# A change to a kernel

A Trainium2 kernel in raw Bass. Each change is traced through the code before it is run; then its result is given, and at the end why.

## The inputs

From the reference program:

~~~python
kernel_name = 'mk_perceiver_d1_seqx_r2_522e7c'
~~~

The reference program's inputs, by name, type and shape:

~~~text
x: float32 [1, 256, 512]
ctx_1024: float32 [1, 25088, 512]
L0_xattn_Wq: float32 [512, 512]
L0_xattn_Wk: float32 [512, 512]
L0_xattn_Wv: float32 [512, 512]
L0_xattn_gq: float32 [32]
L0_xattn_bq: float32 [32]
L0_xattn_gk: float32 [32]
L0_xattn_bk: float32 [32]
L0_xattn_Wp: float32 [512, 512]
L0_xattn_bp: float32 [512]
L0_attn_qkv_w: float32 [512, 1536]
L0_attn_qkv_b: float32 [1536]
L0_attn_out_w: float32 [512, 512]
L0_attn_out_b: float32 [512]
L0_ffn_ln_g: float32 [512]
L0_ffn_ln_b: float32 [512]
L0_ffn_router_w: float32 [512, 8]
L0_ffn_up_W: float32 [8, 512, 2048]
L0_ffn_up_b: float32 [8, 2048]
L0_ffn_down_W: float32 [8, 2048, 512]
L0_ffn_down_b: float32 [8, 512]
L0_ffn_spec0_W: float32 [2, 2048, 2048]
L0_ffn_spec0_b: float32 [2, 2048]
L0_ffn_ln0_g: float32 [2, 2048]
L0_ffn_ln0_b: float32 [2, 2048]
L0_ffn_spec1a_W: float32 [2, 2048, 1024]
L0_ffn_spec1a_b: float32 [2, 1024]
L0_ffn_spec1b_W: float32 [2, 1024, 2048]
L0_ffn_spec1b_b: float32 [2, 2048]
L0_ffn_ln1_g: float32 [2, 2048]
L0_ffn_ln1_b: float32 [2, 2048]
L0_ffn_spec2_W: float32 [2, 2048, 2048]
L0_ffn_spec2_b: float32 [2, 2048]
~~~

## The kernel

This version passes the check below. Parts that the changes do not touch are left out, as marked.

~~~python
from contextlib import ExitStack
import concourse.bass as bass
from concourse import mybir
TOK, C, H, D = 256, 512, 16, 32
NK = 25088
P = 128
TT, CT = TOK // P, C // P
KT = NK // P
HG = P // D
NG = H // HG
# ... lines 11 to 16 stand in the diff
LAYERS = [
    ("up0", "gelu", 4, "xn", "h1", 0),
    ("up1", "gelu", 4, "xn", "h2", 1),
    ("spec0", "norm", 16, "h1", "pre", 0),
    ("spec1a", "gelu", 16, "h2", "h1", 1),
    ("spec1b", "norm", 8, "h1", "pre", 1),
    ("down0", "down", 16, "h2", "y", 0),
    ("up2", "gelu", 4, "xn", "h1", 2),
    ("spec2", "gelu", 16, "h1", "h2", 2),
    ("down2", "down", 16, "h2", "y", 2),
    ("up3", "gelu", 4, "xn", "h2", 3),
# ... lines 28 to 36 left out
LAST_READER = {"up0": ("down1", 1), "up1": ("down3", 1), "spec1a": ("spec0", 0), "norm spec0": ("spec1a", 0),
               "up2": ("spec1b", 0), "spec2": ("down0", 0), "norm spec1b": ("spec2", 0), "up3": ("down2", 0)}
# ... lines 39 to 53 left out
CHUNK_BASE, FILL_BASE, EARLY_BASE, STAGE_BASE = {}, {}, {}, {}
# ... lines 55 to 62 left out
SOURCE = {"spec0": "up0", "spec1a": "up1", "spec1b": "spec1a", "spec2": "up2",
          "down0": "spec0", "down1": "spec1b", "down2": "spec2", "down3": "up3"}
COLS, BIAS_COLS = {}, 0
# ... lines 66 to 72 left out
def perceiver_block(nc, a, out, NKT=KT):
    f32, f32r = mybir.dt.float32, mybir.dt.float32r
    ALU, ACT, AX = mybir.AluOpType, mybir.ActivationFunctionType, mybir.AxisListType.X
    nq = (NKT - 4) // UNROLL
    life = ExitStack()
    with life:
        def sb(name, shape, dt=f32, scope=life):
            return scope.enter_context(nc.sbuf_tensor(name, shape, dt))
        def ps(name, shape, scope):
            return scope.enter_context(nc.psum_tensor(name, shape, f32))
# ... lines 83 to 85 left out
        def once(name):
            if name not in named:
                named[name] = sem(name)
            return named[name]
# ... lines 90 to 104 left out
        for i in range(WR):
            if i == WR // 2:
                late_slots = ExitStack()
                qkv_w = sb("qkv_w", [P, CT, 3 * C], f32, late_slots)
                wp = sb("wp", [P, CT, C], f32, late_slots)
# ... lines 110 to 114 left out
        xn = sb("x_norm", [P, TT, C])
        ident = sb("ident", [P, P])
        neg_half = sb("neg_half", [P, 1])
        stat = sb("stat", [P, 4, 32])
        row_stat = sb("row_stat", [P, TT, 6])
        row_mean = sb("row_mean", [P, TT, 2])
# ... lines 121 to 124 left out
        rows = sb("bias_rows", [P, 5, C], f32, early)
        out_w = sb("out_w", [P, CT, C], f32, early)
        lnv = sb("ln_rows", [P, 2, C], f32, early)
        attn = ExitStack()
        raw = [sb(f"ctx_raw{i}", [P, CT, P], f32, attn) for i in range(4)]
        ctx_hi = [sb(f"ctx_hi{i}", [P, CT, P], f32r, attn) for i in range(2)]
        ctx_lo = [sb(f"ctx_lo{i}", [P, CT, P], f32r, attn) for i in range(2)]
        wk_hi = sb("wk_hi", [P, CT, C], f32r, attn)
        wk_lo = sb("wk_lo", [P, CT, C], f32r, attn)
        wv_hi = sb("wv_hi", [P, CT, C], f32r, attn)
        wv_lo = sb("wv_lo", [P, CT, C], f32r, attn)
        q_hi = sb("q_hi", [P, NG, TOK], f32r, attn)
        q_lo = sb("q_lo", [P, NG, TOK], f32r, attn)
        k_c = sb("k_centred", [P, H, D], f32, attn)
        k_sq = sb("k_sq", [P, H, D], f32, attn)
        k_var = sb("k_var", [P, 3, H], f32, attn)
        k_eps = sb("k_eps", [P, 1], f32, attn)
        k_n = sb("k_n", [P, H, D], f32, attn)
        kt_hi = [sb(f"kt_hi{i}", [P, NG, P], f32r, attn) for i in range(2)]
        kt_lo = [sb(f"kt_lo{i}", [P, NG, P], f32r, attn) for i in range(2)]
        v_sb = [sb(f"v_sb{i}", [P, C], f32, attn) for i in range(4)]
        probs = [early_probs, [sb(f"odd_probs{i}", [P, HG, 2, TOK], f32, attn) for i in range(2)]]
        zeros = probs[1][1][:, 0].rearrange("p j t -> p (j t)")
        psum_a = ExitStack()
        o_ps = ps("o_ps", [P, NG, TOK], psum_a)
        kv_ps = ps("kv_ps", [P, 2, C], psum_a)
        s_ps = ps("s_ps", [P, HG, 2, TOK], psum_a)
# ... lines 152 to 173 stand in the diff
        pre = sb("pre", [P, FT, TOK], f32, ffn)
        stage = [sb(f"stage{i}", [P, TOK], f32, ffn) for i in range(4)]
        sq = [sb(f"sq{i}", [P, 4, TOK], f32, ffn) for i in range(2)]
        sq_total = sb("sq_total", [P, 4, TOK], f32, ffn)
        hid["xn"] = (sb("xn_hi", [P, CT, TOK], f32r, ffn), sb("xn_lo", [P, CT, TOK], f32r, ffn))
        gate_t = sb("gate_t", [E, TOK], f32, ffn)
        mean_w = sb("mean_w", [P, P], f32, ffn)
# ... lines 181 to 186 left out
        y_ps = ps("y_ps", [P, TT, C], psum_f)
        f_ps = ps("f_ps", [P, 4, 512], psum_f)
        m_ps = ps("m_ps", [P, 2, 512], psum_f)
# ... lines 190 to 193 left out
        nx_t, nx = pre[:, 0:CT], as_rows(pre[:, 8:12])
        q_turned_in = s_ps[:, 0:2].rearrange("p a b t -> p (a b) t")
        k_dram = [nc.dram_tensor(f"k_dram{i}", (P, HG, C // HG), f32).ap() for i in range(2)]
# ... lines 197 to 207 left out
        s_made, probs_made, av_made = sem("s_made"), sem("probs_made"), sem("av_made")
        v_copied = sem("v_copied")
        w_in = [sem(f"w_in{i}") for i in range(RAW)]
        w_hi_made, w_lo_made, w_used = sem("w_hi_made"), sem("w_lo_made"), sem("w_used")
# ... lines 212 to 221 left out
        def wait(eng, s, v):
            if not isinstance(v, int) or v > 0:
                eng.wait_ge(s, v)
# ... lines 225 to 238 left out
        def per_row(ap2, n):
            return ap2.unsqueeze(2).to_broadcast([ap2.shape[0], ap2.shape[1], n])
        def repeat(ap2, n):
            return ap2.unsqueeze(1).to_broadcast([ap2.shape[0], n, ap2.shape[1]])
# ... lines 243 to 262 left out
        def _(sp):
            for name, dst in (("x", x), ("wq", wq), ("wk", wk), ("wv", wv), ("head_vecs", head_vecs)):
                sp.dma_start(dst[:], a[name]).then_inc(once(name + "_in"), 16)
            def load_ctx(it, r):
                wait(sp, ctx_lo_made, n_of(it, r, 1, -3))
# ... lines 268 to 275 left out
            for name, dst in (("bias_rows", rows), ("out_w", out_w), ("ln_rows", lnv),
                              ("router_w", router_w), ("down_b", down_b), ("bias_cols", vec)):
                sp.dma_start(dst[:], a[name]).then_inc(once(name + "_in"), 16)
            sp.wait_ge(once("q_parts_made"), 1)
            for name, dst in (("wp", wp), ("qkv_w", qkv_w)):
                sp.dma_start(dst[:], a[name]).then_inc(once(name + "_in"), 16)
            def put_keys(it, r):
                sp.wait_ge(k_blocked, n_of(it, r, 1, 1))
                for b in range(HG):
                    sp.dma_start(k_dram[r % 2][:, b].rearrange("(q d) n -> d q n", q=HG),
                                 k_blocks[r % 2][b * D:(b + 1) * D]).then_inc(k_put[r % 2], 16)
            def get_keys(it, r):
                sp.wait_ge(k_put[r % 2], moved(it, r, HG))
# ... lines 289 to 308 left out
        def _(pool):
            g = nc.gpsimd
            own, count = sem("pool_own"), [0]
            def link(ins):
                count[0] += 1
                ins.then_inc(own, 1)
                pool.wait_ge(own, count[0])
            def deviations(n, tag):
                pool.wait_ge(once(tag + "_var"), 1)
                g.tensor_tensor(stat[:, 2, 0:n], stat[:, 3, 0:n], neg_half[:].to_broadcast([P, n]),
                                ALU.pow).then_inc(once(tag + "_dev"), 1)
# ... lines 320 to 322 left out
            link(g.affine_select(out=ident[:], in_=ident[:], compare_op=ALU.not_equal, fill=1.0,
                                 base=0, pattern=[[-1, P]], channel_multiplier=1))
            c3 = centre[:].rearrange("p (b d) -> p b d", b=HG)
            link(g.memset(centre[:], -1.0 / D))
            link(g.affine_select(out=c3, in_=c3, compare_op=ALU.is_ge, fill=0.0, base=0,
                                 pattern=[[-D, HG], [0, D]], channel_multiplier=1))
            link(g.affine_select(out=c3, in_=c3, compare_op=ALU.is_ge, fill=0.0, base=D - 1,
                                 pattern=[[D, HG], [0, D]], channel_multiplier=-1))
            g.tensor_tensor(centre[:], centre[:], ident[:], ALU.add).then_inc(once("consts"), 1)
# ... lines 332 to 334 left out
            def low_part(it, r):
                pool.wait_ge(ctx_hi_made, n_of(it, r, 1, 1))
                wait(pool, v_made, n_of(it, r, 1, -1))
                g.tensor_tensor(ctx_lo[r % 2][:], raw[r % 4][:], ctx_hi[r % 2][:].bitcast(f32),
                                ALU.subtract).then_inc(ctx_lo_made, 1)
            def deviation(it, r):
                pool.wait_ge(k_sum_made, n_of(it, r, 1, 1))
                g.tensor_tensor(k_var[:, 1], k_var[:, 0], k_eps[:].to_broadcast([P, H]), ALU.add)\
                    .then_inc(k_var_made, 1)
                pool.wait_ge(k_var_made, n_of(it, r, 1, 1))
                wait(pool, k_normed, n_of(it, r))
                g.tensor_tensor(k_var[:, 2], k_var[:, 1], neg_half[:].to_broadcast([P, H]), ALU.pow)\
# ... lines 347 to 353 left out
            deviations(TT * H, "q")
            deviation(0, 0)
            step(0, 1)
            step(0, 2)
            step(0, 3)
            with pool.Fori(0, nq - 1) as it:
                for r in range(4, 8):
                    step(it, r)
            for r in range(4, 8):
                step(nq - 1, r, last=(r == 7))
# ... lines 364 to 386 stand in the diff
            def sigmoid(it, r, half):
                act.wait_ge(s_made, n_of(it, r, 2, half + 1))
                wait(act, av_made, n_of(it, r, 2, half - 1))
                s.activation(probs[r % 2][half][:], s_ps[:], ACT.Sigmoid).then_inc(probs_made, 1)
            def square(it, r):
                act.wait_ge(k_made, n_of(it, r, 1, 1))
                wait(act, k_sum_made, n_of(it, r))
                s.activation(k_sq[:].rearrange("p h d -> p (h d)"), kv_ps[:, 0], ACT.Square,
                             scale=float(D) ** -0.5).then_inc(k_sq_made, 1)
                wait(act, k_normed, n_of(it, r))
                s.activation(k_c[:].rearrange("p h d -> p (h d)"), kv_ps[:, 0], ACT.Copy)\
# ... lines 398 to 407 left out
            two_tiles(0, 2)
            with act.Fori(0, nq) as it:
                two_tiles(it, 4)
                two_tiles(it, 6)
            for half in range(2):
                sigmoid(nq, 2, half)
# ... lines 414 to 420 stand in the diff
                s.activation(w_hi[i][:], w_raw[i % RAW][:], ACT.Copy).then_inc(w_hi_made, 1)
# ... lines 422 to 430 stand in the diff
            def column(key, half, q, per_q, more):
                first, per = COLS[key]
                i = at(half, per, q, per_q, first + more)
                return vec[:, i:i + 1] if isinstance(i, int) else vec[:, bass.ds(i, 1)]
            def wait_free(half, writer):
                reader, back = LAST_READER[writer]
                if half >= back:
                    act.wait_ge(w_used, (half - back) * CHUNKS_HALF + CHUNK_BASE[reader] + CHUNKS[reader] + 4)
            def apply(half, norm, n):
                k0 = NORMS.index(norm)
                act.wait_ge(scaled, half * 8 + 4 * k0 + n // 4 + 1)
                act.wait_ge(h_made, half * TILES_HALF + STAGE_BASE[norm] + n + 1)
                if n == 0:
                    wait_free(half, "norm " + norm)
                targets = [stage[n % 4][:], hid[NORM_OUT[norm]][0][:, n]]
                for dst in targets[:1] if vector_high(norm, n) else targets:
                    ins = s.activation(dst, pre[:, n], ACT.Gelu if k0 == 0 else ACT.Identity,
# ... lines 448 to 450 left out
            def squares(half, norm):
                k0 = NORMS.index(norm)
# ... lines 453 to 457 left out
            for half in range(HALVES):
                for name, kind, kt, src, dst, e in LAYERS:
                    per = OUT_TILES[name] // CHUNKS[name]
                    if half == 0 and name == "spec0":
                        act.wait_ge(once("logits_less_max"), 1)
                        s.activation(rt[:, 1], rt[:, 0], ACT.Exp).then_inc(once("router_exp"), 1)
                    if kind == "gelu":
                        wait_free(half, name)
                    for q in quads(act, name, kt):
                        for i in range(4):
# ... lines 468 to 494 left out
                            step, norm = hook(name, q, i)
# ... lines 496 to 498 left out
        def _(dve):
            v = nc.vector
            own, count = sem("dve_own"), [0]
            def link(ins):
                count[0] += 1
                ins.then_inc(own, 1)
                dve.wait_ge(own, count[0])
                return ins
            def low(half, q, base, i):
                dve.wait_ge(w_hi_made, at(half, CHUNKS_HALF, q, 4, base + i + 1))
                v.tensor_tensor(w_lo[i][:], w_raw[i % RAW][:], w_hi[i][:].bitcast(f32), ALU.subtract)\
                    .then_inc(w_lo_made, 1)
            def row_stats(src, tag):
# ... lines 512 to 514 left out
                v.tensor_scalar(stat[:, 3, 0:TT], row_mean[:, :, 1], 1e-5, None, ALU.add)\
                    .then_inc(once(tag + "_var"), 1)
                dve.wait_ge(once(tag + "_dev"), 1)
            def layernorm_rows(dst, src, tag):
                row_stats(src, tag)
                for i in range(TT):
                    v.tensor_scalar(dst[:, i], src[:, i], row_mean[:, i, 0:1], stat[:, 2, i:i + 1],
                                    ALU.subtract, ALU.mult).then_inc(once(tag + "n_made"), 1)
            def layernorm(dst, src, cen, sqr, eps, tag, meanwhile):
# ... lines 524 to 527 left out
                dve.sem_inc(once(tag + "_read"), 1)
                link(v.tensor_tensor(sqr, cen, cen, ALU.mult))
                link(v.tensor_reduce(stat[:, 1, 0:n], sqr, AX, ALU.add))
                v.tensor_scalar(stat[:, 3, 0:n], stat[:, 1, 0:n], 1.0 / w, eps, ALU.mult, ALU.add)\
                    .then_inc(once(tag + "_var"), 1)
                meanwhile()
                dve.wait_ge(once(tag + "_dev"), 1)
                link(v.tensor_tensor(dst, cen, per_row(stat[:, 2, 0:n], w), ALU.mult))
            def high_part(it, r):
# ... lines 537 to 542 left out
                wait(dve, v_made, n_of(it, r, 1, -1))
                v.tensor_copy(ctx_hi[r % 2][:], raw[r % 4][:]).then_inc(ctx_hi_made, 1)
            def split_keys(it, r):
                dve.wait_ge(k_moved[r % 2], moved(it, r))
                wait(dve, s_made, n_of(it, r, 2, -2))
# ... lines 548 to 551 left out
                v.tensor_tensor(lo, rows_, hi.bitcast(f32), ALU.subtract).then_inc(kt_lo_made, 1)
            def copy_values(it, r):
                dve.wait_ge(v_made, n_of(it, r, 1, 1))
                wait(dve, av_made, n_of(it, r, 2, -4))
                v.tensor_copy(v_sb[r % 4][:], kv_ps[:, 1]).then_inc(v_copied, 1)
            def sum_squares(it, r):
                dve.wait_ge(k_sq_made, n_of(it, r, 1, 1))
                v.tensor_reduce(k_var[:, 0], k_sq[:], AX, ALU.add).then_inc(k_sum_made, 1)
            def normalise(it, r):
                dve.wait_ge(k_kept, n_of(it, r, 1, 1))
                dve.wait_ge(k_dev_made, n_of(it, r, 1, 1))
                wait(dve, k_blocked, n_of(it, r))
# ... lines 564 to 566 left out
                wait(dve, kt_lo_made, n_of(it, r, 1, -1))
                v.transpose(k_blocks[r % 2][:].rearrange("p q (g k) -> p q g k", g=NG),
                            k_n[:].rearrange("p (g q) d -> p q g d", g=NG)).then_inc(k_blocked, 1)
# ... lines 570 to 588 left out
            v.tensor_copy(x_t[:], o_ps[:]).then_inc(once("x_t_made"), 1)
# ... lines 590 to 594 left out
            dve.sem_inc(once("wk_split"), 1)
# ... lines 596 to 603 left out
            gq, bq, gk, bk = (repeat(head_vecs[:, i], TT * H) for i in range(4))
            link(v.tensor_tensor(qn, qn, gq, ALU.mult))
            link(v.tensor_tensor(qn, qn, bq, ALU.add))
            link(v.tensor_scalar(big[0][:], big[0][:], float(D) ** -0.5, None, ALU.mult))
            link(v.tensor_tensor(tmp, qn, bk, ALU.mult))
            link(v.tensor_reduce(stat[:, 0, 0:TT * H], tmp, AX, ALU.add))
            link(v.tensor_tensor(qn, qn, gk, ALU.mult))
            link(v.tensor_tensor(tmp[:, :, 0:D - 1], qn[:, :, 0:D - 1],
                                 qn[:, :, D - 1:D].to_broadcast([P, TT * H, D - 1]), ALU.subtract))
            v.tensor_copy(tmp[:, :, D - 1], stat[:, 0, 0:TT * H]).then_inc(once("q_rows_made"), 1)
            dve.wait_ge(once("q_turned"), 1)
            link(v.tensor_copy(q_hi[:], q_turned_in))
            v.tensor_tensor(q_lo[:], q_turned_in, q_hi[:].bitcast(f32), ALU.subtract)\
# ... lines 617 to 621 left out
            split_keys(0, 0)
            normalise(0, 1)
            copy_values(0, 1)
            two_tiles(0, 2)
            with dve.Fori(0, nq - 1) as it:
                two_tiles(it, 4)
                two_tiles(it, 6)
# ... lines 629 to 698 stand in the diff
                rows_ = slice(i * P, (i + 1) * P)
                dve.wait_ge(once("nx_turned"), i + 1)
                link(v.tensor_copy(xn_hi[:, :, rows_], turned[i]))
                v.tensor_tensor(xn_lo[:, :, rows_], turned[i], xn_hi[:, :, rows_].bitcast(f32),
                                ALU.subtract).then_inc(once("xn_split"), 1)
# ... lines 704 to 713 stand in the diff
                lg = m_ps[:, 0, 0:TT * E].rearrange("p (t e) -> p t e", t=TT)
                link(v.tensor_reduce(rt[:, 2, :, 0], lg, AX, ALU.max))
                v.tensor_tensor(rt[:, 0], lg, per_row(rt[:, 2, :, 0], E), ALU.subtract)\
                    .then_inc(once("logits_less_max"), 1)
            def router_gates():
                dve.wait_ge(once("router_exp"), 1)
                link(v.tensor_reduce(rt[:, 2, :, 0], rt[:, 1], AX, ALU.add))
                link(v.reciprocal(rt[:, 2, :, 1], rt[:, 2, :, 0]))
                link(v.tensor_tensor(rt[:, 3], rt[:, 1], per_row(rt[:, 2, :, 1], E), ALU.mult))
                dve.wait_ge(once("router_consts"), 1)
                shape = [P, TT, E, E]
                mine = rt[:, 3].unsqueeze(3).to_broadcast(shape)
                others = rt[:, 3].unsqueeze(2).to_broadcast(shape)
                link(v.tensor_tensor(cmp[0][:], others, mine, ALU.is_gt))
                link(v.tensor_tensor(cmp[1][:], others, mine, ALU.is_equal))
                link(v.tensor_tensor(cmp[1][:], cmp[1][:], lower[:].unsqueeze(1).to_broadcast(shape), ALU.mult))
                link(v.tensor_tensor(cmp[0][:], cmp[0][:], cmp[1][:], ALU.add))
                link(v.tensor_reduce(rt[:, 4], cmp[0][:], AX, ALU.add))
                link(v.tensor_scalar(rt[:, 4], rt[:, 4], 2.0, None, ALU.is_lt))
                link(v.tensor_tensor(rt[:, 5], rt[:, 4], rt[:, 3], ALU.mult))
                link(v.tensor_reduce(rt[:, 2, :, 0], rt[:, 5], AX, ALU.add))
                link(v.reciprocal(rt[:, 2, :, 1], rt[:, 2, :, 0]))
                v.tensor_tensor(rt[:, 5], rt[:, 5], per_row(rt[:, 2, :, 1], E), ALU.mult)\
                    .then_inc(once("gates"), 1)
            def low_tile(half, q, per_q, name, dst, n):
# ... lines 739 to 742 left out
                v.tensor_tensor(lo, stage[n % 4][:], hi.bitcast(f32), ALU.subtract).then_inc(h_made, 1)
            def low_applied(half, norm, n):
                dve.wait_ge(applied, half * (2 * FT) + FT * NORMS.index(norm) + n + 1)
# ... lines 746 to 748 left out
                v.tensor_tensor(lo, stage[n % 4][:], hi.bitcast(f32), ALU.subtract).then_inc(h_made, 1)
            def normalisation(half, step, norm):
                k0 = NORMS.index(norm) if norm else 0
                var, root, scratch = moment[:, 1], moment[:, 2], moment[:, 3]
                if step == "mean":
# ... lines 754 to 756 left out
                    for k in range(4):
                        part = pre[:, 4 * k:4 * k + 4]
# ... lines 759 to 786 left out
                if step == "scale":
                    for k in range(4):
                        part = pre[:, 4 * k:4 * k + 4]
                        v.tensor_tensor(part, part, repeat(root, 4), ALU.mult).then_inc(scaled, 1)
# ... lines 791 to 797 left out
            def add_expert(half, name, e, i):
# ... lines 799 to 804 left out
                v.scalar_tensor_tensor(x[:, i], y_ps[:, i], rt[:, 5, i, (E // 2) * half + e:(E // 2) * half + e + 1],
                                       x[:, i], ALU.mult, ALU.add).then_inc(y_read, 1)
            def router_step(name, q, i):
# ... lines 808 to 810 left out
                if (name, q, i) == ("spec1b", 1, 0):
                    dve.wait_ge(once("x_with_rows"), 1)
                    for t in range(TT):
                        dve.wait_ge(y_made, t + 1)
                        v.tensor_tensor(x[:, t], x[:, t], y_ps[:, t], ALU.add).then_inc(y_read, 1)
# ... lines 816 to 843 left out
        def _(pe):
            t = nc.tensor
            def turn_rows(dst, src_rows, made, turned):
                for i in range(TT):
                    pe.wait_ge(once(made), i + 1)
                    for c in range(CT):
                        ins = t.transpose(dst(c, i), src_rows[:, i, c * P:(c + 1) * P], ident[:])
                    ins.then_inc(once(turned), 1)
            pe.wait_ge(once("consts"), 1)
            pe.wait_ge(once("wk_in"), 16)
            for c in range(CT):
                for b in range(CT):
                    dst = s_ps[:, c, b // 2, (b % 2) * P:(b % 2 + 1) * P]
# ... lines 857 to 866 left out
            def project(it, r, which, c, n):
                hi, lo = ((wk_hi, wk_lo), (wv_hi, wv_lo))[which]
                left, right = ((ctx_hi, hi), (ctx_lo, hi), (ctx_hi, lo))[n]
                ins = t.matmul(kv_ps[:, which], left[r % 2][:, c], right[:, c],
                               start=(c == 0 and n == 0), stop=(c == CT - 1 and n == 2))
                if c == CT - 1 and n == 2:
                    ins.then_inc((k_made, v_made)[which], 1)
            def projection(it, r, first, last):
                for m in range(first, last):
                    if m == 0:
                        pe.wait_ge(ctx_lo_made, n_of(it, r, 1, 1))
                        wait(pe, k_kept, n_of(it, r))
                    if m == 12:
                        wait(pe, v_copied, n_of(it, r))
                    project(it, r, m // 12, m % 12 // 3, m % 3)
            def scores(it, r, half):
                pe.wait_ge(kt_lo_made, n_of(it, r, 1, 1))
                wait(pe, probs_made, n_of(it, r, 2, half))
                hi, lo = kt_hi[r % 2], kt_lo[r % 2]
                for j in range(2):
                    grp = 2 * half + j
                    for n, (k, q) in enumerate(((hi, q_hi), (hi, q_lo), (lo, q_hi))):
                        for h in range(HG):
                            own = slice(D * h, D * h + D)
# ... lines 891 to 893 left out
            def attend(it, r, half):
                pe.wait_ge(probs_made, n_of(it, r, 2, half + 1))
                pe.wait_ge(v_copied, n_of(it, r, 1, 1))
                for j in range(2):
                    grp = 2 * half + j
                    for h in range(HG):
                        first = P * grp + D * h
                        ins = t.matmul(o_ps[D * h:D * h + D, grp], v_sb[r % 4][:, first:first + D],
                                       probs[r % 2][half][:, h, j], start=False, stop=False, skip_group_check=True)
                ins.then_inc(av_made, 1)
# ... lines 904 to 919 left out
            ins.then_inc(av_made, 2)
# ... lines 921 to 924 left out
            for grp in range(NG):
                for i in range(TT):
                    ins = t.transpose(q_turned_in[:, grp, i * P:(i + 1) * P],
                                      big[1][:, i, grp * P:(grp + 1) * P], ident[:])
            ins.then_inc(once("q_turned"), 1)
            pe.wait_ge(once("q_parts_made"), 1)
            pe.sem_inc(w_used, 2)
# ... lines 932 to 936 left out
            scores(nq, 2, 0)
            for tile in (0, 1):
                for half in range(2):
                    attend(nq, tile, half)
            scores(nq, 2, 1)
            scores(nq, 3, 0)
            for half in range(2):
                attend(nq, 2, half)
# ... lines 945 to 1009 stand in the diff
                    pe.wait_ge(once("nx_t_made"), TT)
                    pe.wait_ge(once("router_w_in"), 16)
                    for t_ in range(TT):
                        for c in range(CT):
                            ins = t.matmul(m_ps[:, 0, t_ * E:(t_ + 1) * E], nx_t[:, c, t_ * P:(t_ + 1) * P],
                                           router_w[:, c], start=(c == 0), stop=(c == CT - 1))
                    ins.then_inc(once("logits"), 1)
                if (name, q, i) == ("spec1a", 1, 3):
                    pe.wait_ge(once("gates"), 1)
                    pe.wait_ge(mean_copied, 1)
                    for t_ in range(TT):
                        ins = t.transpose(m_ps[0:E, 0, TOK + t_ * P:TOK + (t_ + 1) * P], rt[:, 5, t_], ident[:])
# ... lines 1022 to 1028 left out
            def moments(half, step, norm):
                k0 = NORMS.index(norm) if norm else 0
# ... lines 1031 to 1040 left out
            for half in range(HALVES):
                for name, kind, kt, src, dst, e in LAYERS:
# ... lines 1043 to 1046 left out
                    def source(k):
                        if src != "xn":
                            made = STAGE_BASE[SOURCE[name]] + k + 1 + 4
                            pe.wait_ge(h_made, half * TILES_HALF + made)
                    for q in quads(pe, name, kt):
                        for i in range(4):
# ... lines 1053 to 1068 left out
                            for j in range(per):
# ... lines 1070 to 1073 left out
                                cols = slice(j * P, (j + 1) * P)
# ... lines 1075 to 1107 left out
        for name, kind, kt, src, dst, e in LAYERS:
# ... lines 1109 to 1143 left out
~~~

## The check

Each version is built for the chip and then run in the instruction-level simulator with its race detector on. The run must end, and the outputs must be finite and agree with the reference within bounds. A version can fail by a data race, a semaphore race, a deadlock, NaN or inf, wrong values, a read of memory that it has not written, or a refusal by the build. The simulator fills memory that was never written with NaN and refuses most reads of bytes that still belong to an earlier tile. The race detector takes semaphore waits and drains, with what follows from them, as order. Queue order serves between TensorE's matmuls and transposes, except in the row-tile case below; on another engine it does not order a compute instruction's write after an earlier compute instruction's read, whatever the distance. It also counts as data races, when nothing orders them, two engines on one PSUM bank and 32-partition quadrant, reads included; two matmuls from different row tiles of one tiling mode into one bank and quadrant; and two Pool instructions in which different Q7 cores both read or both write the same 16 partitions, the cores being counted from each operand's start partition. A wait on an engine's compute instruction covers its earlier compute instructions. Most reads of SBUF or PSUM bytes last written under another tensor's name are refused, padding included.

## Change 1, to the kernel above

~~~diff
--- before.py
+++ after.py
@@ -11,6 +11,7 @@
 F, E, HALVES = 2048, 8, 2
 FT = F // P
 UNROLL = 4
+Q, K, V = 0, 1, 2
 CHUNK = 2048
 WR = 4
 RAW = 2
@@ -152,22 +153,27 @@
         psum_a.close()
         attn.close()
         mid = ExitStack()
+        qkv = sb("qkv", [P, TT, 3 * C], f32, mid)
+        qk_t = sb("qk_t", [P, 2, NG, TOK], f32, mid)
+        first_scores = sb("first_scores", [P, HG, NG, P], f32, mid)
+        later_scores = sb("later_scores", [P, HG, NG, P], f32, mid)
+        mid_t = sb("mid_t", [P, CT, TOK], f32, mid)
+        causal = sb("causal", [P, P], f32, mid)
+        ones = sb("ones", [P, P], f32, mid)
+        norm = sb("norm", [P, TT, H], f32, mid)
         o_t = sb("o_t", [P, NG, TOK], f32, mid)
-        qkv = sb("qkv", [P, TT, 3 * C], f32, mid)
         qk_min = sb("qk_min", [P, TT, 2 * C], f32, mid)
-        qk_max = sb("qk_max", [P, TT, 2 * C], f32, mid)
-        ones = sb("ones", [P, D], f32, mid)
-        qk_t = sb("qk_t", [P, 2, NG, TOK], f32, mid)
-        mid_t = sb("mid_t", [P, CT, TOK], f32, mid)
-        causal = sb("causal", [P, TOK + P], f32, mid)
-        masked = [sb(f"masked{i}", [P, TOK + P], f32, mid) for i in range(8)]
-        lin_norm = sb("lin_norm", [P, CT, TOK], f32, mid)
+        qk_new = sb("qk_new", [P, TT, 2 * C], f32, mid)
         mid.close()
         early.close()
         psum_m = ExitStack()
-        pm = ps("pm", [P, 4, 512], psum_m)
-        po = ps("po", [P, 4, 512], psum_m)
+        mid_ps = ps("mid_ps", [P, 8, 512], psum_m)
         psum_m.close()
+        cross_bank, x1_bank, key_sum_bank = (2, 3), ((4, 5), (6, 7)), (4, 5)
+        piece_bank = {(0, K): 0, (0, Q): 1, (0, V): 6, (1, K): 7, (1, Q): 2, (1, V): 3}
+        turned_bank = {(0, K): 0, (0, Q): 1, (1, K): 7, (1, Q): 2}
+        old_bank, new_bank = (0, 1, 4, 6), (2, 3, 5, 7)
+        first_values_bank, later_values_bank, self_bank = 5, (4, 0), (6, 7)
         ffn = ExitStack()
         hid = {n: (sb(f"{n}_hi", [P, FT, TOK], f32r, ffn), sb(f"{n}_lo", [P, FT, TOK], f32r, ffn))
                for n in ("h1", "h2")}
@@ -364,23 +370,28 @@
             pool.wait_ge(once("xn_made"), TT)
             pool.wait_ge(once("bias_rows_in"), 16)
             g.tensor_tensor(x[:], x[:], repeat(rows[:, 0], TT), ALU.add).then_inc(once("x_offset"), 1)
-            pool.wait_ge(once("attention_done"), 2)
+            pool.wait_ge(once("o_low"), 1)
+            pool.wait_ge(once("o_high"), 1)
             link(g.memset(causal[:], 1.0))
-            for first, n in ((0, TOK), (TOK, P)):
-                link(g.affine_select(out=causal[:, first:first + n], in_=causal[:, first:first + n],
-                                     compare_op=ALU.is_ge, fill=0.0, base=0, pattern=[[1, n]],
-                                     channel_multiplier=-1))
+            link(g.affine_select(out=causal[:], in_=causal[:], compare_op=ALU.is_ge, fill=0.0, base=0,
+                                 pattern=[[1, P]], channel_multiplier=-1))
             g.memset(ones[:], 1.0).then_inc(once("mid_consts"), 1)
-            deviations(TT, "x1")
+            def half_deviations(tag, first, n):
+                for i in range(TT):
+                    pool.wait_ge(once(tag + "_var"), i + 1)
+                    cols = slice(first + n * i, first + n * (i + 1))
+                    g.tensor_tensor(stat[:, 2, cols], stat[:, 3, cols], neg_half[:].to_broadcast([P, n]),
+                                    ALU.pow).then_inc(once(tag + "_dev"), 1)
+            half_deviations("x1", 0, 1)
             pool.wait_ge(once("x1n_made"), TT)
             g.tensor_tensor(x[:], x[:], repeat(rows[:, 1], TT), ALU.add).then_inc(once("x1_offset"), 1)
-            pool.wait_ge(once("x2_made"), TT)
+            pool.wait_ge(once("x2_made"), 1)
             link(g.memset(mean_w[:], 1.0 / F))
             link(g.memset(lower[:], 1.0))
             g.affine_select(out=lower[:], in_=lower[:], compare_op=ALU.is_ge, fill=0.0, base=-1,
                             pattern=[[1, E], [-1, E]], channel_multiplier=0)\
                 .then_inc(once("router_consts"), 1)
-            deviations(2 * TT, "x2")
+            half_deviations("x2", 4, 2)
         @block.scalar
         def _(act):
             s = nc.scalar
@@ -414,7 +425,7 @@
             for half in range(2):
                 sigmoid(nq, 3, half)
             act.wait_ge(av_made, 2 * (NKT + 1))
-            s.activation(o_t[:, 2:4], o_ps[:, 2:4], ACT.Copy).then_inc(once("attention_done"), 1)
+            s.activation(o_t[:, 2:4], o_ps[:, 2:4], ACT.Copy).then_inc(once("o_high"), 1)
             def high(half, q, base, i):
                 act.wait_ge(w_in[i % RAW], at(half, 8 * CHUNKS_HALF, q, 32, 8 * base + 16 * (i // 2 + 1)))
                 act.wait_ge(w_used, at(half, CHUNKS_HALF, q, 4, base + i + 1))
@@ -422,9 +433,39 @@
             high(0, 0, 0, 0)
             high(0, 0, 0, 1)
             for i in range(TT):
-                act.wait_ge(once("qk_min_made"), i + 1)
-                s.activation(qk_min[:, i], qk_min[:, i], ACT.Exp).then_inc(once("qk_exp"), 1)
+                act.wait_ge(once("x1n_turned"), i + 1)
+                s.activation(mid_t[:, 2:4, i * P:(i + 1) * P],
+                             mid_ps[:, x1_bank[i][1], 0:2 * P].rearrange("p (c t) -> p c t", c=2),
+                             ACT.Copy).then_inc(once("x1_t_high"), 1)
+            def exponential(i, which):
+                act.wait_ge(once("qk_min_made"), 2 * i + (1 if which == K else 2))
+                part = qk_min[:, i, which * C:(which + 1) * C]
+                s.activation(part, part, ACT.Exp).then_inc(once("qk_exp"), 1)
+            def copy_turned(i, which):
+                act.wait_ge(once("qk_turned"), 2 * i + (1 if which == K else 2))
+                s.activation(qk_t[:, which, :, i * P:(i + 1) * P],
+                             mid_ps[:, turned_bank[i, which]].rearrange("p (g t) -> p g t", g=NG),
+                             ACT.Copy).then_inc(once("qk_t_made"), 1)
+            for i in range(TT):
+                exponential(i, K)
+                exponential(i, Q)
+            copy_turned(0, K)
+            copy_turned(0, Q)
             high(0, 0, 0, 2)
+            copy_turned(1, K)
+            copy_turned(1, Q)
+            act.wait_ge(once("first_values"), 1)
+            s.activation(mid_t[:, :, 0:P], mid_ps[:, first_values_bank].rearrange("p (c t) -> p c t", c=CT),
+                         ACT.Copy).then_inc(once("first_values_t"), 1)
+            act.wait_ge(once("old_scores"), 1)
+            for h in (3, 2, 0, 1):
+                s.activation(first_scores[:, h], mid_ps[:, old_bank[h]].rearrange("p (g t) -> p g t", g=NG),
+                             ACT.Copy).then_inc(once("old_copied"), 1)
+            for j in range(2):
+                act.wait_ge(once("later_values"), j + 1)
+                s.activation(mid_t[:, 2 * j:2 * j + 2, P:TOK],
+                             mid_ps[:, later_values_bank[j], 0:TOK].rearrange("p (c t) -> p c t", c=2),
+                             ACT.Copy).then_inc(once("later_values_t"), 1)
             high(0, 0, 0, 3)
             act.sem_inc(f_read, 4)
             act.wait_ge(once("bias_cols_in"), 16)
@@ -629,70 +670,85 @@
             two_tiles(nq - 1, 4)
             two_tiles(nq - 1, 6)
             split_keys(nq, 3)
-            dve.wait_ge(av_made, 2 * (NKT + 1))
-            v.tensor_copy(o_t[:, 0:2], o_ps[:, 0:2]).then_inc(once("attention_done"), 1)
+            dve.wait_ge(av_made, 2 * (NKT + 1) - 1)
+            v.tensor_copy(o_t[:, 0:2], o_ps[:, 0:2]).then_inc(once("o_low"), 1)
             dve.wait_ge(once("x_offset"), 1)
             for i in range(TT):
                 dve.wait_ge(once("cross_made"), i + 1)
-                link(v.tensor_tensor(x[:, i], x[:, i], pm[:, i], ALU.add))
-            layernorm_rows(xn, x, "x1")
+                link(v.tensor_tensor(x[:, i], x[:, i], mid_ps[:, cross_bank[i]], ALU.add))
+                link(v.bn_stats(row_stat[:, i], x[:, i]))
+                link(v.bn_aggr(row_mean[:, i], row_stat[:, i]))
+                v.tensor_scalar(stat[:, 3, i:i + 1], row_mean[:, i, 1:2], 1e-5, None, ALU.add)\
+                    .then_inc(once("x1_var"), 1)
+            for i in range(TT):
+                dve.wait_ge(once("x1_dev"), i + 1)
+                v.tensor_scalar(xn[:, i], x[:, i], row_mean[:, i, 0:1], stat[:, 2, i:i + 1],
+                                ALU.subtract, ALU.mult).then_inc(once("x1n_made"), 1)
             for i in range(TT):
                 dve.wait_ge(once("x1n_turned"), i + 1)
-                v.tensor_copy(mid_t[:, :, i * P:(i + 1) * P],
-                              po[:, i].rearrange("p (c t) -> p c t", c=CT)).then_inc(once("x1_t_made"), 1)
+                v.tensor_copy(mid_t[:, 0:2, i * P:(i + 1) * P],
+                              mid_ps[:, x1_bank[i][0], 0:2 * P].rearrange("p (c t) -> p c t", c=2))\
+                    .then_inc(once("x1_t_low"), 1)
+            def with_bias(i, which, n):
+                dve.wait_ge(once("piece_made"), n)
+                return v.tensor_tensor(qkv[:, i, which * C:(which + 1) * C], mid_ps[:, piece_bank[i, which]],
+                                       rows[:, 2 + which], ALU.add)
+            def feature(i, which):
+                n = 3 * i + (1 if which == K else 2)
+                part = slice(which * C, (which + 1) * C)
+                link(with_bias(i, which, n))
+                v.tensor_scalar(qk_min[:, i, part], qkv[:, i, part], 0.0, None, ALU.min)\
+                    .then_inc(once("qk_min_made"), 1)
+                dve.wait_ge(once("qk_exp"), 2 * i + (1 if which == K else 2))
+                return v.scalar_tensor_tensor(qk_new[:, i, part], qkv[:, i, part], 0.0, qk_min[:, i, part],
+                                              ALU.max, ALU.add)
+            def normalise_queries(i):
+                by_head = [t[:, i, 0:C].rearrange("p (h d) -> p h d", h=H) for t in (qk_min, qk_new)]
+                dve.wait_ge(once("key_sums"), i + 1)
+                link(v.tensor_tensor(qk_min[:, i, 0:C], mid_ps[:, key_sum_bank[i]], qk_new[:, i, 0:C], ALU.mult))
+                link(v.tensor_reduce(norm[:, i], by_head[0], AX, ALU.add))
+                link(v.tensor_scalar(norm[:, i], norm[:, i], 1e-6, None, ALU.add))
+                link(v.reciprocal(norm[:, i], norm[:, i]))
+                v.tensor_tensor(by_head[1], by_head[1], per_row(norm[:, i], D), ALU.mult)\
+                    .then_inc(once("queries_made"), 1)
             low(0, 0, 0, 0)
-            low(0, 0, 0, 1)
             for i in range(TT):
-                dve.wait_ge(once("qkv_made"), i + 1)
-                link(v.tensor_tensor(qkv[:, i], pm[:, 0:3].rearrange("p a b -> p (a b)"),
-                                     rows[:, 2:5].rearrange("p a b -> p (a b)"), ALU.add))
-                dve.sem_inc(once("qkv_copied"), 1)
-                v.tensor_scalar(qk_min[:, i], qkv[:, i, 0:2 * C], 0.0, None, ALU.min)\
-                    .then_inc(once("qk_min_made"), 1)
-                link(v.tensor_scalar(qk_max[:, i], qkv[:, i, 0:2 * C], 0.0, None, ALU.max))
-                dve.wait_ge(once("qk_exp"), i + 1)
-                v.tensor_tensor(qk_max[:, i], qk_max[:, i], qk_min[:, i], ALU.add)\
-                    .then_inc(once("qk_made"), 1)
-            for i in range(TT):
-                dve.wait_ge(once("qk_turned"), i + 1)
-                for k in range(2):
-                    v.tensor_copy(qk_t[:, k, :, i * P:(i + 1) * P],
-                                  po[:, 2 * i + k].rearrange("p (g t) -> p g t", g=NG))\
-                        .then_inc(once("qk_t_made"), 1)
+                feature(i, K).then_inc(once("keys_made"), 1)
+                link(feature(i, Q))
+                if i == 0:
+                    with_bias(i, V, 3).then_inc(once("values_made"), 1)
+                normalise_queries(i)
+                if i == 0:
+                    low(0, 0, 0, 1)
+            with_bias(1, V, 6).then_inc(once("values_made"), 1)
             dve.wait_ge(once("mid_consts"), 1)
-            for h in range(H):
-                dve.wait_ge(once("lin_scores"), h + 1)
-                wait(dve, once("lin_used"), h // HG - 1)
-                v.tensor_tensor(masked[h % 8][:], pm[:, h % 4, 0:TOK + P], causal[:], ALU.mult)\
-                    .then_inc(once("lin_masked"), 1)
-            for grp in range(NG):
-                dve.wait_ge(once("lin_used"), grp + 1)
-                values, weights = po[:, grp, 0:TOK], po[:, grp, TOK:2 * TOK]
-                link(v.tensor_scalar(lin_norm[:, grp], weights, 1e-6, None, ALU.add))
-                link(v.reciprocal(lin_norm[:, grp], lin_norm[:, grp]))
-                v.tensor_tensor(mid_t[:, grp], values, lin_norm[:, grp], ALU.mult)\
-                    .then_inc(once("lin_t_made"), 1)
-            low(0, 0, 0, 2)
-            low(0, 0, 0, 3)
+            dve.wait_ge(once("first_scores"), 1)
+            for h in range(HG):
+                v.tensor_tensor(first_scores[:, h], mid_ps[:, old_bank[h]].rearrange("p (g t) -> p g t", g=NG),
+                                repeat(causal[:], NG), ALU.mult).then_inc(once("first_masked"), 1)
+            dve.wait_ge(once("new_scores"), 1)
+            for h in range(HG):
+                v.tensor_tensor(later_scores[:, h], mid_ps[:, new_bank[h]].rearrange("p (g t) -> p g t", g=NG),
+                                repeat(causal[:], NG), ALU.mult).then_inc(once("later_masked"), 1)
             dve.wait_ge(once("x1_offset"), 1)
+            dve.wait_ge(once("ln_rows_in"), 16)
             for i in range(TT):
                 dve.wait_ge(once("self_made"), i + 1)
-                v.tensor_tensor(x[:, i], x[:, i], pm[:, 2 + i], ALU.add).then_inc(once("x2_made"), 1)
-            dve.wait_ge(once("x2_made"), TT)
-            for i in range(TT):
+                link(v.tensor_tensor(x[:, i], x[:, i], mid_ps[:, self_bank[i]], ALU.add))
+                dve.sem_inc(once("x2_made"), 1)
                 link(v.bn_stats(row_stat[:, i], x[:, i]))
                 link(v.bn_aggr(row_mean[:, i], row_stat[:, i]))
-            v.tensor_scalar(stat[:, 3, 0:TT], row_mean[:, :, 1], 1.0 + 1e-5, 1e-10, ALU.mult, ALU.add)
-            v.tensor_scalar(stat[:, 3, TT:2 * TT], row_mean[:, :, 1], 1e-5, None, ALU.add)\
-                .then_inc(once("x2_var"), 1)
-            dve.wait_ge(once("ln_rows_in"), 16)
-            for i in range(TT):
+                v.tensor_scalar(stat[:, 3, 4 + 2 * i:5 + 2 * i], row_mean[:, i, 1:2], 1.0 + 1e-5, 1e-10,
+                                ALU.mult, ALU.add)
+                v.tensor_scalar(stat[:, 3, 5 + 2 * i:6 + 2 * i], row_mean[:, i, 1:2], 1e-5, None, ALU.add)\
+                    .then_inc(once("x2_var"), 1)
                 link(v.scalar_tensor_tensor(nx[:, i], x[:, i], row_mean[:, i, 0:1], lnv[:, 0],
                                             ALU.subtract, ALU.mult))
-            dve.wait_ge(once("x2_dev"), 1)
-            for i in range(TT):
-                v.scalar_tensor_tensor(nx[:, i], nx[:, i], stat[:, 2, i:i + 1], lnv[:, 1],
+                dve.wait_ge(once("x2_dev"), i + 1)
+                v.scalar_tensor_tensor(nx[:, i], nx[:, i], stat[:, 2, 4 + 2 * i:5 + 2 * i], lnv[:, 1],
                                        ALU.mult, ALU.add).then_inc(once("nx_made"), 1)
+                if i == 0:
+                    low(0, 0, 0, 2)
             turned = [y_ps[:, i].rearrange("p (c t) -> p c t", c=CT) for i in range(TT)]
             xn_hi, xn_lo = hid["xn"]
             for i in range(TT):
@@ -704,10 +760,11 @@
             for i in range(TT):
                 v.tensor_copy(nx_t[:, :, i * P:(i + 1) * P], turned[i]).then_inc(once("nx_t_made"), 1)
             for i in range(TT):
-                v.tensor_scalar(xn[:, i], x[:, i], row_mean[:, i, 0:1], stat[:, 2, TT + i:TT + i + 1],
+                v.tensor_scalar(xn[:, i], x[:, i], row_mean[:, i, 0:1], stat[:, 2, 5 + 2 * i:6 + 2 * i],
                                 ALU.subtract, ALU.mult).then_inc(once("xn_rows_made"), 1)
             dve.wait_ge(once("xn_rows_made"), TT)
             v.tensor_tensor(x[:], x[:], xn[:], ALU.add).then_inc(once("x_with_rows"), 1)
+            low(0, 0, 0, 3)
             dve.sem_inc(h_made, 4)
             def router_logits():
                 dve.wait_ge(once("logits"), 1)
@@ -945,65 +1002,99 @@
             scores(nq, 3, 1)
             for half in range(2):
                 attend(nq, 3, half)
-            pe.wait_ge(once("attention_done"), 2)
+            def cross(c, i):
+                return t.matmul(mid_ps[:, cross_bank[i]], o_t[:, c, i * P:(i + 1) * P], wp[:, c],
+                                start=(c == 0), stop=(c == CT - 1))
             pe.wait_ge(once("wp_in"), 16)
+            pe.wait_ge(once("o_low"), 1)
+            for c in range(2):
+                for i in range(TT):
+                    cross(c, i)
+            pe.wait_ge(once("o_high"), 1)
             for i in range(TT):
+                cross(2, i)
+                cross(3, i).then_inc(once("cross_made"), 1)
+            turn_rows(lambda c, i: mid_ps[:, x1_bank[i][c // 2], c % 2 * P:(c % 2 + 1) * P], xn, "x1n_made",
+                      "x1n_turned")
+            def piece(i, which):
+                pe.wait_ge(once("x1_t_low"), TT if which == V else i + 1)
+                pe.wait_ge(once("x1_t_high"), i + 1)
                 for c in range(CT):
-                    ins = t.matmul(pm[:, i], o_t[:, c, i * P:(i + 1) * P], wp[:, c],
-                                   start=(c == 0), stop=(c == CT - 1))
-                ins.then_inc(once("cross_made"), 1)
-            turn_rows(lambda c, i: po[:, i, c * P:(c + 1) * P], xn, "x1n_made", "x1n_turned")
+                    ins = t.matmul(mid_ps[:, piece_bank[i, which]], mid_t[:, c, i * P:(i + 1) * P],
+                                   qkv_w[:, c, which * C:(which + 1) * C], start=(c == 0), stop=(c == CT - 1))
+                ins.then_inc(once("piece_made"), 1)
+            def key_sums(i):
+                pe.wait_ge(once("mid_consts"), 1)
+                for j in range(i + 1):
+                    pe.wait_ge(once("keys_made"), j + 1)
+                    ins = t.matmul(mid_ps[:, key_sum_bank[i]], (causal if j == i else ones)[:],
+                                   qk_new[:, j, C:2 * C], start=(j == 0), stop=(j == i))
+                ins.then_inc(once("key_sums"), 1)
+            def turn(i, which):
+                pe.wait_ge(once("keys_made" if which == K else "queries_made"), i + 1)
+                for grp in range(NG):
+                    ins = t.transpose(mid_ps[:, turned_bank[i, which], grp * P:(grp + 1) * P],
+                                      qk_new[:, i, which * C + grp * P:which * C + (grp + 1) * P], ident[:])
+                ins.then_inc(once("qk_turned"), 1)
+            def lin_scores(banks, keys, queries, made):
+                for grp in range(NG):
+                    for h in range(HG):
+                        own = slice(D * h, D * h + D)
+                        ins = t.matmul(mid_ps[:, banks[h], grp * P:(grp + 1) * P],
+                                       qk_t[own, K, grp, keys * P:(keys + 1) * P],
+                                       qk_t[own, Q, grp, queries * P:(queries + 1) * P], start=True, stop=True)
+                ins.then_inc(once(made), 1)
+            def lin_values(dst, grp, keys, scores, start, stop):
+                for h in range(HG):
+                    first = 2 * C + P * grp + D * h
+                    ins = t.matmul(dst[D * h:D * h + D], qkv[:, keys, first:first + D], scores[:, h, grp],
+                                   start=start, stop=stop, skip_group_check=True)
+                return ins
             pe.wait_ge(once("qkv_w_in"), 16)
-            for i in range(TT):
-                pe.wait_ge(once("x1_t_made"), i + 1)
-                wait(pe, once("qkv_copied"), i)
-                for k in range(3):
-                    for c in range(CT):
-                        ins = t.matmul(pm[:, k], mid_t[:, c, i * P:(i + 1) * P],
-                                       qkv_w[:, c, k * C:(k + 1) * C], start=(c == 0), stop=(c == CT - 1))
-                ins.then_inc(once("qkv_made"), 1)
+            for which in (K, Q, V):
+                piece(0, which)
+            key_sums(0)
+            piece(1, K)
+            piece(1, Q)
             pe.sem_inc(w_used, 2)
-            for i in range(TT):
-                pe.wait_ge(once("qk_made"), i + 1)
-                for k in range(2):
-                    for grp in range(NG):
-                        ins = t.transpose(po[:, 2 * i + k, grp * P:(grp + 1) * P],
-                                          qk_max[:, i, k * C + grp * P:k * C + (grp + 1) * P], ident[:])
-                ins.then_inc(once("qk_turned"), 1)
-            def lin_scores(h):
-                grp, first = h // HG, D * (h % HG)
-                q, k = (qk_t[first:first + D, i, grp] for i in range(2))
-                pe.wait_ge(once("qk_t_made"), 2 * TT)
-                wait(pe, once("lin_masked"), h - 3)
-                t.matmul(pm[:, h % 4, 0:TOK], k[:, 0:P], q, start=True, stop=True)
-                t.matmul(pm[:, h % 4, TOK:TOK + P], k[:, P:TOK], q[:, P:TOK], start=True, stop=True)\
-                    .then_inc(once("lin_scores"), 1)
-            def lin_values(grp):
-                pe.wait_ge(once("lin_masked"), HG * (grp + 1))
-                for j in range(2):
-                    for i in range(TT):
-                        for h in range(HG):
-                            head = HG * grp + h
-                            left = ones[:] if j else qkv[:, i, 2 * C + D * head:2 * C + D * (head + 1)]
-                            ins = t.matmul(po[D * h:D * h + D, grp, j * TOK + i * P:(j + 1) * TOK],
-                                           left, masked[head % 8][:, i * TOK:TOK + i * P],
-                                           start=(i == 0), stop=(i == TT - 1), skip_group_check=True)
-                ins.then_inc(once("lin_used"), 1)
-            pe.wait_ge(once("mid_consts"), 1)
-            for h in range(HG):
-                lin_scores(h)
+            turn(0, K)
+            turn(0, Q)
+            key_sums(1)
+            piece(1, V)
+            pe.wait_ge(once("qk_t_made"), 2)
+            pe.wait_ge(once("values_made"), 1)
+            lin_scores(old_bank, 0, 0, "first_scores")
+            turn(1, K)
+            turn(1, Q)
+            pe.wait_ge(once("first_masked"), HG)
             for grp in range(NG):
-                if grp + 1 < NG:
-                    for h in range(HG):
-                        lin_scores(HG * (grp + 1) + h)
-                lin_values(grp)
-            pe.wait_ge(once("lin_t_made"), NG)
+                ins = lin_values(mid_ps[:, first_values_bank, grp * P:(grp + 1) * P], grp, 0, first_scores,
+                                 True, True)
+            ins.then_inc(once("first_values"), 1)
+            pe.wait_ge(once("qk_t_made"), 4)
+            lin_scores(old_bank, 0, 1, "old_scores")
+            pe.wait_ge(once("first_values_t"), 1)
+            pe.wait_ge(once("values_made"), 2)
+            lin_scores(new_bank, 1, 1, "new_scores")
             pe.wait_ge(once("out_w_in"), 16)
-            for i in range(TT):
-                for c in range(CT):
-                    ins = t.matmul(pm[:, 2 + i], mid_t[:, c, i * P:(i + 1) * P], out_w[:, c],
-                                   start=(c == 0), stop=(c == CT - 1))
-                ins.then_inc(once("self_made"), 1)
+            pe.wait_ge(once("old_copied"), 1)
+            for c in range(CT):
+                ins = t.matmul(mid_ps[:, self_bank[0]], mid_t[:, c, 0:P], out_w[:, c],
+                               start=(c == 0), stop=(c == CT - 1))
+            ins.then_inc(once("self_made"), 1)
+            pe.wait_ge(once("old_copied"), HG)
+            pe.wait_ge(once("later_masked"), HG)
+            for j in range(2):
+                for grp in (2 * j, 2 * j + 1):
+                    dst = mid_ps[:, later_values_bank[j], (grp - 2 * j) * P:(grp - 2 * j + 1) * P]
+                    lin_values(dst, grp, 0, first_scores, True, False)
+                    ins = lin_values(dst, grp, 1, later_scores, False, True)
+                ins.then_inc(once("later_values"), 1)
+            for c in range(CT):
+                pe.wait_ge(once("later_values_t"), c // 2 + 1)
+                ins = t.matmul(mid_ps[:, self_bank[1]], mid_t[:, c, P:TOK], out_w[:, c],
+                               start=(c == 0), stop=(c == CT - 1))
+            ins.then_inc(once("self_made"), 1)
             turn_rows(lambda c, i: y_ps[:, i, c * P:(c + 1) * P], nx, "nx_made", "nx_turned")
             def router(name, q, i):
                 if (name, q, i) == ("up1", 0, 0):
~~~

### Trace

1. Hunks in order.
 - Constants Q, K, V = 0, 1, 2.
 - PSUM becomes one `mid_ps` of 8 banks with bank tables.
 - Pool: waits `o_low`/`o_high`, a [P,P] `causal`, per-half deviations, `x2_made` threshold 1.
 - Scalar: `o_high`, half of the turned x1, exponentials per piece, copies of `qk_t`, scores and values, with `high(0,0,0,2)` moved among them.
 - Vector: early `o_low`, split layernorms, `feature`, `normalise_queries`, masks, and moved `low` calls.
 - Vector tail: new `stat` columns, `low(0,0,0,3)` later.
 - PE: the middle is rewritten, with `pe.sem_inc(w_used, 2)` between `piece(1, Q)` and `turn(0, K)`.

2. Does the early `o_low` read collide with the last attend? `o_ps` is [P,4,256] fp32, so groups 0,1 are one bank and 2,3 the next. The wait `2*(NKT+1)-1` covers everything up to half 0 of the last tile; half 1 has `grp = 2*half + j` = 2,3. The banks differ, so nothing collides.

3. Cross into banks 2,3. `cross` for c = 0,1 starts after `o_low`, while `o_ps` bank 1 is read by ScalarE. Banks 2,3 were `kv_ps`; attends of the last tile waited `v_copied`, and the key half had been read long before by the keys chain. c = 2,3 wait `o_high`. Each bank holds one group at a time, with `start` at c=0 only. Closed.

4. x1 turns into banks 4,5 (i=0) and 6,7 (i=1). VectorE reads 4 and 6, ScalarE 5 and 7. `piece(0,V)` writes bank 6 and waits `x1_t_low` 2; `piece(1,K)` writes bank 7 and waits `x1_t_high` 2. `key_sums(0)` writes 4, covered by `x1_t_low`; `key_sums(1)` writes 5, covered by `x1_t_high`. Pieces 0 and 1 go to 0,1, whose old contents were `o_ps`, finished by `o_low` and `o_high`. `piece(1,Q)` and `piece(1,V)` use 2,3, whose `cross` results were read before `x1n_made`. All close.

5. `piece_made` numbering: issue order is 0K, 0Q, 0V, 1K, 1Q, 1V, giving 1..6. `feature` waits 3i+1 and 3i+2, the V adds wait 3 and 6. These agree. `qk_exp` and `qk_min_made` run 1..4 in K,Q order on both sides.

6. Is there a cycle? VectorE: `feature(0,K)`, `feature(0,Q)`, V, then `key_sums` 1, which needs `keys_made` 1 and Pool's `mid_consts`; both precede. `low(0,0,0,1)` needs `w_hi_made` 2, issued by ScalarE before the turns. ScalarE exponentials of i=1 need VectorE's `feature(1,·)`, needing pieces 1K and 1Q, which need no later ScalarE item. `turn(0,Q)` needs `queries_made` 1. `qk_turned` order is 0K,0Q,1K,1Q = 1..4, matching `copy_turned`. No cycle among the printed lines.

7. Scores. `lin_scores(old_bank,...)` puts head h in banks 0,1,4,6, so the four row tiles never share a bank; the Trainium skill's PSUM page names two row tiles in one bank and quadrant as a collision. Bank 0 and 1 were freed by `qk_t_made` 2, bank 4 by `queries_made` 1, bank 6 by `values_made` 1. The rewrite with the old scores follows `first_masked` 4. `new_bank` 2,3,5,7: 2 and 7 by `qk_t_made` 4, 3 by `values_made` 2, 5 by `first_values_t`. Closed.

8. `first_scores` is overwritten by ScalarE after `old_scores`, whose matmul follows the first values in PE order, so its earlier readers are done. Bank 6 for `self_bank[0]` is head 3, copied first in `(3, 2, 0, 1)`. Banks 4 and 0 wait `old_copied` 4. Bank 7 waits `later_masked` 4. In `lin_values` each group's start and its accumulation complete before the next group's start, so cleared bits harm no open sum.

9. The weight ring against `qkv_w`. `qkv_w` and `wp` are opened at `i == WR // 2` in a scope named `late_slots`, inside the loop over the ring slots. Sizes per partition: `qkv_w` 4*1536*4 = 24576 B, `wp` 8192 B, together 32768. A chunk is 2048 fp32 = 8192 B, and slots 2,3 have hi and lo: 4*8192 = 32768. So these tensors lie under slots 2 and 3, which also explains why `high(…,2)` waits `w_used >= 3`, an increment that the old code gave after all qkv matmuls. The lines that close the scope are left out, but the sizes and the gating agree.

10. Is the gate still after the last `qkv_w` read? PE now issues `piece(0,·)`, `key_sums(0)`, `piece(1,K)`, `piece(1,Q)`, `pe.sem_inc(w_used, 2)`, `turn(0,K)`, `turn(0,Q)`, `key_sums(1)`, `piece(1,V)`. `w_used` reaches 4 with `piece(1,V)` not issued. That piece reads `qkv_w[:, c, 1024:1536]`: for c=0 bytes 4096..6143 and for c=1 bytes 10240..12287 of the region. The slot's first tile covers 0..8191, its second 8192..16383. Whichever of hi and lo comes first, `w_hi[2]` covers V columns.

11. Does another wait order `high(0,0,0,2)` after `piece(1,V)`? ScalarE just before it waits `qk_turned` 2, signalled by `turn(0,Q)`, which precedes `key_sums(1)` and `piece(1,V)`. Its `w_in[0] >= 32` is the third chunk's load; the load's slot comes free through `low(0,0,0,0)`, issued before all features. Even `low(0,0,0,1)` follows only `normalise_queries(0)`, which needs `key_sums` 1. `w_hi_made` and `w_lo_made` carry nothing of PE's later work. The reverse order is absent too: `piece(1,V)` waits only `x1_t_low` and `x1_t_high`. The next ScalarE item touching later PE work, `copy_turned(1,K)`, stands after the write. The read and the write are unordered.

12. Remaining: `x2_made` at 1 lets Pool write `mean_w` and VectorE write `nx[:, 0]` while PE still works on half 1. Their bytes relative to `mid` depend on the `early` tensors and are not worked out here, so no fault is claimed. The `stat` columns 4..7 match `half_deviations("x2", 4, 2)`. New operands are fp32, with no Pool operand in PSUM.

13. Forecast: the bank schedule, counts and masks hold. The fault met first is ScalarE's write of `w_hi[2]` against PE's `piece(1,V)` read of `qkv_w`, unordered on every schedule, which the detector should name as a data race.

Verdict before the run: it fails with a data race (chance of passing: 7 in 100).

### Result

The version failed with a data race.

~~~text
RaceCondition: Single-core race (core 0)
WRITE(w_hi2) without proper synchronization with prior op READ(qkv_w) which is PE instruction #17338, but this WRITE is only synchronized with PE instructions through #17335.
Prior Instruction I-5067 :  PE Matmult wait:S[x1_t_high]>=2 out=[dt.float32@mid_ps_set+1536:[[4096, 128], [1, 512]]] in=[dt.float32@qkv_w_set+1024:[[6144, 128], [1, 512]], dt.float32@mid_t_set+128:[[1024, 128], [1, 128]]] start_tensor_calc=True stop_tensor_calc=False tile_size=(128, 128) tile_position=(0, 0) 
Current Instruction I-526 : ACT Activation wait:S[w_used]>=3 out=[dt.float32r@w_hi2_set:[[2048, 128], [1, 2048]]] in=[dt.float32@w_raw0_set:[[2048, 128], [1, 2048]], 0, 1, 0] func=ActivationFunctionType.Copy  update:S[w_hi_made]++1
~~~

## Trying a fix

Steps 9 to 11 found this fault. PE #17338 is `piece(1, V)` at c=0, reading `qkv_w` from column 1024; ACT's `w_hi2` write is `high(0, 0, 0, 2)`. #17335 ends `turn(0, Q)`; two `key_sums(1)` matmuls lie between. ScalarE needs `piece_made` 6, which signals the read's completion.

~~~diff
--- before.py
+++ after.py
@@ -452,4 +452,5 @@
             copy_turned(0, K)
             copy_turned(0, Q)
+            act.wait_ge(once("piece_made"), 6)
             high(0, 0, 0, 2)
             copy_turned(1, K)
~~~

The sixth `piece_made` increment rides on the last matmul of `piece(1, V)`, so it covers every `qkv_w` read before slots 2 and 3 are written. No cycle arises: `key_sums(1)` needs `keys_made` 2, whose exponential ScalarE issues earlier, and `low(0, 0, 0, 1)` needs only `w_hi_made` 2. No space or count changes. The remaining risk is an overlap of `nx` or `mean_w` with the middle tensors, which is not worked out here. Chance of passing: 85 in 100.

The patched version passed the check.

The pass confirms that waiting for `piece_made` 6 orders the last `qkv_w` read before ScalarE writes the slot; the patched version was not run on a chip. It cures the fault. It gives up the overlap of `high(0, 0, 0, 2)` with `key_sums(1)` and `piece(1, V)`. `pe.sem_inc(w_used, 2)` still announces the release before `piece(1, V)` and could be moved behind it.

## Why change 1 failed

The deciding rule comes from the code and the message: the first write of shared bytes under a new name must be ordered after the last read under the old one. The earlier kernel incremented `w_used` after all qkv matmuls and put `high(0, 0, 0, 2)` behind both `qk_min_made` waits, which need `qkv_made` 2.

A chip would be exposed: the Trainium skill's overview says engines run in parallel and unsynchronized access to the same memory is a real hazard.

The trace in hindsight. The forecast was right. Steps 10 and 11 decided it, and their byte ranges recount correctly.

Step 12 is false in "`x2_made` at 1 lets Pool write `mean_w` and VectorE write `nx[:, 0]`": only Pool waits on `x2_made`; VectorE's first write of `nx[:, 0]` does not hang on it, and comes after `self_made` 1 and its own `link` waits.

Step 9 rested on left-out lines for the closing of `late_slots`; the message settles the overlap of `w_hi2` with `qkv_w`. Step 3's key half rested on left-out lines, and step 12 left the `early` layout open; the patched version's pass meets no fault there in the simulator.

To carry over. When matmuls are reordered around a semaphore increment that releases a reused buffer, list every later read of the old tensor and find a completion wait on the last one before the first write under the new name.
